# A change to a kernel

A Trainium2 kernel in Tile for eight cores. Each change is traced through the code before it is run; then its result is given, and at the end why.

## The inputs

From the reference program:

~~~python
kernel_name = 'mk_seq_preln_d2_jaxref_r4_ba83b3'
~~~

The reference program's inputs, by name, type and shape, before any split over the cores:

~~~text
L0_attn_x: bfloat16 [8, 512, 256]
L0_attn_Wq: bfloat16 [256, 256]
L0_attn_Aq: bfloat16 [256, 8]
L0_attn_Bq: bfloat16 [8, 256]
L0_attn_Wk: bfloat16 [256, 256]
L0_attn_Ak: bfloat16 [256, 8]
L0_attn_Bk: bfloat16 [8, 256]
L0_attn_Wv: bfloat16 [256, 256]
L0_attn_Av: bfloat16 [256, 8]
L0_attn_Bv: bfloat16 [8, 256]
L0_attn_Wp: bfloat16 [256, 256]
L0_ffn_gate_w: bfloat16 [8, 256]
L0_ffn_gate_bank: bfloat16 [8, 256, 512]
L0_ffn_up_bank: bfloat16 [8, 256, 512]
L0_ffn_down_bank: bfloat16 [8, 512, 256]
L1_attn_W_in: bfloat16 [3072, 256]
L1_attn_b_in: bfloat16 [3072]
L1_attn_W_out: bfloat16 [256, 1024]
L1_attn_b_out: bfloat16 [256]
L1_ffn_w_gate: bfloat16 [704, 256]
L1_ffn_w_up: bfloat16 [704, 256]
L1_ffn_w_down: bfloat16 [256, 704]
~~~

## The kernel

This version passes the check below.

~~~python
import numpy as np
from concourse import mybir
F32 = mybir.dt.float32
BF16 = mybir.dt.bfloat16
AF = mybir.ActivationFunctionType
ALU = mybir.AluOpType
AX = mybir.AxisListType
T = 512
NT = 4
D = 256
GR = 128
NG = 11
NSLOT = GR * NG
ALL8 = ("core_a", "core_b", "hbm")
def input_shard_spec():
    return {
        "L0_attn_x": (ALL8, None, None),
        "L1_attn_W_in": (ALL8, None),
        "L1_attn_W_out": (None, ALL8),
        "L1_ffn_w_gate": (ALL8, None),
        "L1_ffn_w_up": (ALL8, None),
        "L1_ffn_w_down": (ALL8, None),
    }
def _bf16_split(v, n):
    import ml_dtypes
    parts, rest = [], np.asarray(v, np.float64)
    for _ in range(n):
        p = rest.astype(np.float32).astype(ml_dtypes.bfloat16)
        parts.append(p)
        rest = rest - p.astype(np.float64)
    return parts
def _consts():
    import ml_dtypes
    bf = ml_dtypes.bfloat16
    start = 2.0 ** (-(2.0 ** (-(np.log2(16) - 3))))
    slopes = np.array([start * start**i for i in range(16)])
    kaug = np.zeros((128, 4, T), bf)
    qaug = np.zeros((128, 1), np.float32)
    j = np.arange(T)
    for h in range(16):
        g, p = divmod(h, 4)
        parts = _bf16_split(-slopes[h] * j, 3)
        for r in range(3):
            kaug[32 * p + 16 + r, g, :] = parts[r]
    for p in range(4):
        qaug[32 * p + 16 : 32 * p + 19, 0] = 1.0
    f = np.arange(32, dtype=np.float32) / 31.0
    theta = (10000.0**f).astype(np.float32)
    pos = np.arange(T, dtype=np.float32)[None, :] / theta[:, None]
    cos = np.tile(np.cos(pos), (4, 1)).astype(bf)
    sn = np.sin(pos)
    sin = np.concatenate([sn, -sn, sn, -sn], 0).astype(bf)
    ident = np.eye(128).astype(bf)
    mask = (np.arange(128)[None, :] >= np.arange(128)[:, None]).astype(bf)
    tri = (np.arange(128)[None, :] > np.arange(128)[:, None]).astype(bf)
    identf = np.eye(128).astype(np.float32)
    iota = np.tile(np.arange(NSLOT, dtype=np.uint16)[None, :], (128, 1))
    pidx = (np.arange(128)[:, None] + 128 * np.arange(NG)[None, :]).astype(np.float32)
    low = np.zeros((8, 8), np.float32)
    low[np.arange(8)[:, None] > np.arange(8)[None, :]] = 1.0
    sml = np.zeros((128, 8 + 64 + 16), np.float32)
    sml[:, 0:8] = np.arange(8, 0, -1)
    sml[:, 8:72] = low.reshape(1, 64)
    sml[:, 72:88] = np.arange(16)
    return dict(tri=tri, identf=identf, iota=iota, pidx=pidx, sml=sml, kaug=kaug, qaug=qaug, cos=cos, sin=sin, ident=ident, mask=mask)
def kernel(tc, ins, outs):
    import contextlib
    from concourse import bass
    nc = tc.nc
    out = outs[0]
    C = {k: nc.inline_tensor(v, name="cst_" + k) for k, v in _consts().items()}
    with contextlib.ExitStack() as es:
        P1 = es.enter_context(tc.sbuf_pool(name="p1", bufs=1))
        W2 = es.enter_context(tc.sbuf_pool(name="w2", bufs=2))
        W4 = es.enter_context(tc.sbuf_pool(name="w4", bufs=5))
        PB = es.enter_context(tc.psum_pool(name="pb", bufs=2))
        PS = es.enter_context(tc.psum_pool(name="ps", bufs=4))
        p0cm = tc.sbuf_pool(name="p0", bufs=1)
        P0 = p0cm.__enter__()
        def big(dt=F32, n=1024):
            return PB.tile([128, n], dt, name="pbig", tag="pbig")
        def small(shape=(128, 512), dt=F32):
            return PS.tile(list(shape), dt, name="psm", tag="psm")
        def cload(name, shape, dt, eng, pool=P1):
            t = pool.tile(shape, dt, name="c_" + name)
            eng.dma_start(out=t[:], in_=C[name][:])
            return t
        def sync_dep(a, b):
            tc.add_manual_dep(a.ins, b.ins.name, mybir.DependencyInfo(mybir.DependencyClass.Sync, mybir.DependencyReason.DATA), reason="order")
        xb = P0.tile([128, NT, D], BF16, name="xb")
        nc.sync.dma_start(out=xb[:], in_=ins["L0_attn_x"][0].rearrange("(t p) d -> p t d", p=128))
        ident = cload("ident", [128, 128], BF16, nc.scalar)
        wnat, anat, bnat = {}, {}, {}
        for n, eng in (("q", nc.sync), ("k", nc.scalar), ("v", nc.gpsimd)):
            wnat[n] = P0.tile([128, 2, D], BF16, name="wnat" + n)
            eng.dma_start(out=wnat[n][:], in_=ins["L0_attn_W" + n][:, :].rearrange("(c p) d -> p c d", p=128))
            anat[n] = P0.tile([128, 2, 8], BF16, name="anat" + n)
            eng.dma_start(out=anat[n][:], in_=ins["L0_attn_A" + n][:, :].rearrange("(c p) r -> p c r", p=128))
            bnat[n] = P0.tile([8, D], BF16, name="bnat" + n)
            eng.dma_start(out=bnat[n][:], in_=ins["L0_attn_B" + n][:, :])
        qaug = cload("qaug", [128, 1], F32, nc.sync)
        kaug = cload("kaug", [128, 4, T], BF16, nc.scalar, P0)
        mask = cload("mask", [128, 128], BF16, nc.sync)
        wp = P0.tile([128, 2, D], BF16, name="wp")
        nc.gpsimd.dma_start(out=wp[:], in_=ins["L0_attn_Wp"][:, :].rearrange("(c p) d -> p c d", p=128))
        gw = P0.tile([8, D], BF16, name="gw")
        nc.gpsimd.dma_start(out=gw[:], in_=ins["L0_ffn_gate_w"][:, :])
        win_s = P0.tile([128, 3, D], BF16, name="win_s")
        nc.gpsimd.dma_start(out=win_s[:], in_=ins["L1_attn_W_in"][:, :].rearrange("(c p) d -> p c d", p=128))
        wo_s = P0.tile([128, 2, 128], BF16, name="wo_s")
        nc.gpsimd.dma_start(out=wo_s[:], in_=ins["L1_attn_W_out"][:, :].rearrange("(c p) d -> p c d", p=128))
        NF = 512 + 704
        fw = P0.tile([88, NF], BF16, name="fw")
        nc.gpsimd.memset(fw[:, 512:1216], 1.0)
        nc.gpsimd.dma_start(out=fw[:, 0:256], in_=ins["L1_ffn_w_gate"][:, :])
        nc.gpsimd.dma_start(out=fw[:, 256:512], in_=ins["L1_ffn_w_up"][:, :])
        nc.gpsimd.dma_start(out=fw[0:32, 512:1216], in_=ins["L1_ffn_w_down"][:, :])
        tri = cload("tri", [128, 128], BF16, nc.sync)
        identf = cload("identf", [128, 128], F32, nc.sync, P0)
        iota = cload("iota", [128, NSLOT], mybir.dt.uint16, nc.sync, P0)
        pidx = cload("pidx", [128, NG], F32, nc.sync)
        sml = cload("sml", [128, 88], F32, nc.sync)
        cosT = cload("cos", [128, T], BF16, nc.sync)
        sinT = cload("sin", [128, T], BF16, nc.sync)
        brow = P1.tile([1, 2048], BF16, name="brow")
        nc.sync.dma_start(out=brow[:], in_=ins["L1_attn_b_in"][0:2048].unsqueeze(0))
        bv = P1.tile([128, 1024], BF16, name="bv")
        nc.sync.dma_start(out=bv[:], in_=ins["L1_attn_b_in"][2048:3072].unsqueeze(0).broadcast_to([128, 1024]))
        bo = P1.tile([128, D], BF16, name="bo")
        nc.sync.dma_start(out=bo[:], in_=ins["L1_attn_b_out"][:].unsqueeze(0).broadcast_to([128, D]))
        mhalf = P1.tile([128, 1], F32, name="mhalf")
        nc.vector.memset(mhalf[:], -0.5)
        ones = P1.tile([128, 128], BF16, name="ones")
        nc.vector.memset(ones[:], 1.0)
        gball = P1.tile([128, 8, 2, 512], BF16, name="gball", tag="m0")
        uball = P1.tile([128, 8, 2, 512], BF16, name="uball", tag="m1")
        dball = P1.tile([128, 8, 4, D], BF16, name="dball", tag="m2")
        x = P1.tile([128, NT, D], F32, name="x")
        nc.vector.tensor_copy(out=x[:], in_=xb[:])
        def ln_tile(t):
            st = W2.tile([128, 6], F32, name="st")
            mv = W2.tile([128, 2], F32, name="mv")
            nc.vector.bn_stats(out=st[:], in_=x[:, t, :])
            nc.vector.bn_aggr(out=mv[:], in_=st[:])
            rs = W2.tile([128, 1], F32, name="rs")
            nc.vector.tensor_scalar_add(rs[:], mv[:, 1:2], 1e-5)
            rstd = W2.tile([128, 1], F32, name="rstd")
            nc.gpsimd.tensor_tensor(out=rstd[:], in0=rs[:], in1=mhalf[:], op=ALU.pow)
            return mv, rstd
        def normalize(dst, t):
            mv, rstd = ln_tile(t)
            return nc.vector.tensor_scalar(out=dst, in0=x[:, t, :], scalar1=mv[:, 0:1], scalar2=rstd[:, 0:1], op0=ALU.subtract, op1=ALU.mult)
        def transposed(dst, src, eng):
            pt = small((128, 2, 128), BF16)
            for c in range(2):
                nc.tensor.transpose(pt[:, c, :], src[:, c * 128 : c * 128 + 128], ident[:])
            if eng is nc.scalar:
                return nc.scalar.copy(out=dst, in_=pt[:])
            return eng.tensor_copy(out=dst, in_=pt[:])
        xn = P0.tile([128, NT, D], BF16, name="xn", tag="xn")
        xT0 = P0.tile([128, 2, T], BF16, name="xT", tag="xT")
        for t in range(NT):
            normalize(xn[:, t, :], t)
            last = transposed(xT0[:, :, t * 128 : t * 128 + 128], xn[:, t, :], nc.scalar)
        wqk = {}
        for n in "qk":
            wqk[n] = P0.tile([128, 2, 16, 32], BF16, name="wT" + n)
            nc.gpsimd.memset(wqk[n][:], 0.0)
        wvT = P0.tile([128, 2, D], BF16, name="wTv")
        for n in "qkv":
            aT = P0.tile([8, D], BF16, name="aT" + n)
            pa = small((8, D), BF16)
            for c in range(2):
                nc.tensor.transpose(pa[:, c * 128 : (c + 1) * 128], anat[n][:, c, :], ident[:])
            nc.vector.tensor_scalar_mul(aT[:], pa[:], 2.0)
            pw = small((128, 2, D))
            for kc in range(2):
                for oc in range(2):
                    nc.tensor.matmul(pw[:, kc, oc * 128 : oc * 128 + 128], lhsT=wnat[n][:, oc, kc * 128 : kc * 128 + 128], rhs=ident[:], start=True, stop=False)
                    nc.tensor.matmul(pw[:, kc, oc * 128 : oc * 128 + 128], lhsT=bnat[n][:, kc * 128 : kc * 128 + 128], rhs=aT[:, oc * 128 : oc * 128 + 128], start=False, stop=True)
            if n == "v":
                nc.vector.tensor_copy(out=wvT[:], in_=pw[:])
            else:
                for kc in range(2):
                    nc.vector.tensor_copy(out=wqk[n][:, kc, :, 0:16], in_=pw[:, kc, :].rearrange("p (h e) -> p h e", e=16))
        wpT = P0.tile([128, 2, D], BF16, name="wpT")
        pp = small((128, 2, D), BF16)
        for g in range(2):
            for c in range(2):
                nc.tensor.transpose(pp[:, g, c * 128 : c * 128 + 128], wp[:, c, g * 128 : g * 128 + 128], ident[:])
        nc.vector.tensor_copy(out=wpT[:], in_=pp[:])
        gwT = P1.tile([128, 2, 8], BF16, name="gwT")
        pg = small((128, 2, 8), BF16)
        for c in range(2):
            nc.tensor.transpose(pg[:, c, :], gw[:, c * 128 : c * 128 + 128], ident[0:8, 0:8])
        nc.vector.tensor_copy(out=gwT[:], in_=pg[:])
        for e in range(0, 8, 2):
            for d_, nm in ((gball, "gate"), (uball, "up"), (dball, "down")):
                i_ = nc.sync.dma_start(out=d_[:, e : e + 2], in_=ins["L0_ffn_%s_bank" % nm][e : e + 2].rearrange("e (c p) h -> p e c h", p=128))
                sync_dep(i_, last)
        NPAIR = (4, 2, 1, 1)
        def attn_tile(t, score, pv, scale, mask_eng, prio=None):
            w = (t + 1) * 128
            for u in range(8 // NPAIR[t]):
                prs = range(u * NPAIR[t], (u + 1) * NPAIR[t])
                ps = big()
                for pi, pr in enumerate(prs):
                    for kb in range(t + 1):
                        for i in range(2):
                            o = i * 512 + pi * w + kb * 128
                            score(ps[:, o : o + 128], i, pr, kb)
                pt = W4.tile([128, 2, 512], BF16, name="pt", tag="pt")
                tot = NPAIR[t] * w
                nc.scalar.activation(out=pt[:, :, 0:tot], in_=ps[:].rearrange("p (i n) -> p i n", i=2)[:, :, 0:tot], func=AF.Exp, scale=scale)
                dg = pt[:, :, 0:tot].rearrange("p i (a n) -> p i a n", n=w)[:, :, :, t * 128 : w]
                mb = mask[:].unsqueeze(1).unsqueeze(1).broadcast_to([128, 2, NPAIR[t], 128])
                mask_eng.tensor_tensor(out=dg, in0=dg, in1=mb, op=ALU.mult)
                for pi, pr in enumerate(prs):
                    for i in range(2):
                        pv(pr, i, [(kb, pt[:, i, pi * w + kb * 128 : pi * w + kb * 128 + 128]) for kb in range(t + 1)])
        qT = P0.tile([128, 4, T], BF16, name="qT")
        kT = P0.tile([128, 4, T], BF16, name="kT")
        for g in range(4):
            pq = small()
            for kc in range(2):
                nc.tensor.matmul(pq[:], lhsT=wqk["q"][:, kc, 4 * g : 4 * g + 4, :].rearrange("p h e -> p (h e)"), rhs=xT0[:, kc, :], start=kc == 0, stop=kc == 1)
            nc.scalar.activation(out=qT[:, g, :], in_=pq[:], func=AF.Identity, bias=qaug[:, 0:1], scale=0.25)
            pk = small()
            for kc in range(2):
                nc.tensor.matmul(pk[:], lhsT=wqk["k"][:, kc, 4 * g : 4 * g + 4, :].rearrange("p h e -> p (h e)"), rhs=xT0[:, kc, :], start=kc == 0, stop=kc == 1)
            nc.vector.tensor_tensor(out=kT[:, g, :], in0=pk[:], in1=kaug[:, g, :], op=ALU.add)
        va = P0.tile([128, NT, 16, 17], BF16, name="va")
        nc.gpsimd.memset(va[:], 1.0)
        for t in range(NT):
            pv_ = small((128, D))
            for kc in range(2):
                nc.tensor.matmul(pv_[:], lhsT=xT0[:, kc, t * 128 : t * 128 + 128], rhs=wvT[:, kc, :], start=kc == 0, stop=kc == 1)
            nc.vector.tensor_copy(out=va[:, t, :, 0:16], in_=pv_[:].rearrange("p (h e) -> p h e", e=16))
        pay_a = [P0.tile([128, 384], BF16, name="pay_a%d" % kc) for kc in range(2)]
        pay_o = P0.tile([128, D], BF16, name="pay_o")
        pay_g = P0.tile([128, 2, 2, 88], BF16, name="pay_g")
        pay_d = P0.tile([88, 8, 32], BF16, name="pay_d")
        ev_a = [P1.tile([128, 8, 384], BF16, name="ev_a%d" % kc) for kc in range(2)]
        ev_o = P1.tile([128, 8, D], BF16, name="ev_o")
        ev_g = P1.tile([128, 8, 2, 2, 88], BF16, name="ev_g")
        ev_d = P1.tile([88, 8, 8, 32], BF16, name="ev_d")
        def quant(dst, src, parts, ncol, pool, tag, meng):
            nb = ncol // 16
            blk = lambda a: a.rearrange("p (b e) -> p b e", e=16)
            sc = pool.tile([parts, nb], F32, name="qsc", tag=tag + "sc")
            nc.vector.tensor_reduce(out=sc[:], in_=blk(src), axis=AX.X, op=ALU.max, apply_absolute_value=True)
            nc.vector.tensor_scalar(out=sc[:], in0=sc[:], scalar1=1.0 / 6.0, scalar2=1e-12, op0=ALU.mult, op1=ALU.max)
            ri = pool.tile([parts, nb], F32, name="qri", tag=tag + "ri")
            nc.vector.reciprocal(ri[:], sc[:])
            nc.vector.tensor_scalar(out=ri[:], in0=ri[:], scalar1=1.0 - 2.0**-22, scalar2=None, op0=ALU.mult)
            xs = pool.tile([parts, ncol], F32, name="qx", tag=tag + "x")
            meng.tensor_tensor(out=blk(xs[:]), in0=blk(src), in1=ri[:].unsqueeze(2).broadcast_to([parts, nb, 16]), op=ALU.mult)
            cc = pool.tile([parts, ncol], F32, name="qc", tag=tag + "c")
            nc.scalar.activation(out=cc[:], in_=xs[:], func=AF.Abs, scale=float(2**22))
            xr = pool.tile([parts, ncol], F32, name="qr", tag=tag + "r")
            nc.vector.scalar_tensor_tensor(out=xr[:], in0=cc[:], scalar=float(2**22), in1=xs[:], op0=ALU.max, op1=ALU.add)
            nc.vector.scalar_tensor_tensor(out=xs[:], in0=cc[:], scalar=float(2**22), in1=xr[:], op0=ALU.max, op1=ALU.subtract, reverse1=True)
            meng.tensor_tensor(out=blk(dst), in0=blk(xs[:]), in1=sc[:].unsqueeze(2).broadcast_to([parts, nb, 16]), op=ALU.mult)
        def prep_attn_weights():
            for kc in range(2):
                pw = small((128, 384), BF16)
                for c in range(3):
                    nc.tensor.transpose(pw[:, c * 128 : c * 128 + 128], win_s[:, c, kc * 128 : kc * 128 + 128], ident[:])
                nc.vector.tensor_copy(out=pay_a[kc][:], in_=pw[:])
            pw = small((128, D), BF16)
            for c in range(2):
                nc.tensor.transpose(pw[:, c * 128 : c * 128 + 128], wo_s[:, c, :], ident[:])
            nc.vector.tensor_copy(out=pay_o[:], in_=pw[:])
            with tc.collective(replica_groups=[list(range(8))], shared_outs=[ev_a[0][:], ev_a[1][:], ev_o[:]], sems=1) as cc:
                (recv,) = cc.sems
                for dst, src in ((ev_a[0][:], pay_a[0][:]), (ev_a[1][:], pay_a[1][:]), (ev_o[:], pay_o[:])):
                    cc.remote_dma_broadcast_einops(dst, src, remote_sem=recv, repeat="R p f -> S p R f")
                cc.wait_inc(recv, 48, acquire=[ev_a[0][:], ev_a[1][:], ev_o[:]])
        def prep_ffn_weights():
            fq = P0.tile([88, NF], BF16, name="fq")
            quant(fq[:], fw[:], 88, NF, P0, "wq", nc.gpsimd)
            pw = small((128, 4, 88), BF16)
            for m in range(2):
                for kc in range(2):
                    nc.tensor.transpose(pw[:, 2 * m + kc, :], fq[:, m * 256 + kc * 128 : m * 256 + kc * 128 + 128], ident[0:88, 0:88])
            nc.vector.tensor_copy(out=pay_g[:].rearrange("p m c f -> p (m c) f"), in_=pw[:])
            pw = small((88, 8, 32), BF16)
            for c in range(8):
                nc.tensor.transpose(pw[:, c, :], fq[0:32, 512 + c * 88 : 512 + c * 88 + 88], ident[0:32, 0:32])
            nc.vector.tensor_copy(out=pay_d[:], in_=pw[:])
            with tc.collective(replica_groups=[list(range(8))], shared_outs=[ev_g[:], ev_d[:]], sems=1) as cc:
                (recv,) = cc.sems
                fl = lambda t, s: t[:].rearrange(s)
                cc.remote_dma_broadcast_einops(fl(ev_g, "p r m c f -> p r (m c f)"), fl(pay_g, "p m c f -> p (m c f)"), remote_sem=recv, repeat="R p f -> S p R f")
                cc.remote_dma_broadcast_einops(fl(ev_d, "p r m c -> p r (m c)"), fl(pay_d, "p m c -> p (m c)"), remote_sem=recv, repeat="R p f -> S p R f")
                cc.wait_inc(recv, 32, acquire=[ev_g[:], ev_d[:]])
        xT1 = P0.tile([128, 2, T], BF16, name="xT1", tag="xT1")
        xn1 = P0.tile([128, NT, D], BF16, name="xn1", tag="xn1")
        pl = P0.tile([128, NT, 8], F32, name="lg")
        for t in range(NT):
            po = small((128, 16, 17))
            def score(ap, i, pr, kb, t=t):
                g, p = pr % 4, 32 * (2 * (pr // 4) + i)
                nc.tensor.matmul(ap, lhsT=kT[p : p + 32, g, kb * 128 : kb * 128 + 128], rhs=qT[p : p + 32, g, t * 128 : t * 128 + 128], start=True, stop=True)
            def pv(pr, i, blocks, po=po):
                h = 4 * (pr % 4) + 2 * (pr // 4) + i
                for kb, b in blocks:
                    nc.tensor.matmul(po[:, h, :], lhsT=b, rhs=va[:, kb, h, :], start=kb == 0, stop=kb == len(blocks) - 1)
            attn_tile(t, score, pv, 1.0, nc.vector)
            rc = W2.tile([128, 16], F32, name="rc")
            nc.vector.reciprocal(rc[:], po[:, :, 16])
            ot = W2.tile([128, D], BF16, name="ot")
            nc.vector.tensor_tensor(out=ot[:].rearrange("p (h e) -> p h e", e=16), in0=po[:, :, 0:16], in1=rc[:].unsqueeze(2).broadcast_to([128, 16, 16]), op=ALU.mult)
            oT = W2.tile([128, 2, 128], BF16, name="oT")
            transposed(oT[:], ot[:], nc.vector)
            py = small((128, D))
            for c in range(2):
                nc.tensor.matmul(py[:], lhsT=oT[:, c, :], rhs=wpT[:, c, :], start=c == 0, stop=c == 1)
            nc.vector.tensor_tensor(out=x[:, t, :], in0=x[:, t, :], in1=py[:], op=ALU.add)
            normalize(xn1[:, t, :], t)
            transposed(xT1[:, :, t * 128 : t * 128 + 128], xn1[:, t, :], nc.vector)
            pg = small((128, 8))
            for kc in range(2):
                nc.tensor.matmul(pg[:], lhsT=xT1[:, kc, t * 128 : t * 128 + 128], rhs=gwT[:, kc, :], start=kc == 0, stop=kc == 1)
            nc.vector.tensor_copy(out=pl[:, t, :], in_=pg[:])
        prep_attn_weights()
        prep_ffn_weights()
        b48 = lambda a: a.unsqueeze(2).broadcast_to([128, NT, 8])
        mx = P1.tile([128, NT], F32, name="mx")
        wt = P1.tile([128, NT, 8], F32, name="wt")
        oh = P1.tile([128, NT, 8], BF16, name="oh")
        nc.vector.tensor_reduce(out=mx[:], in_=pl[:], axis=AX.X, op=ALU.max)
        nc.vector.tensor_tensor(out=wt[:], in0=pl[:], in1=b48(mx[:]), op=ALU.is_ge)
        nc.vector.tensor_tensor(out=wt[:], in0=wt[:], in1=sml[:, 0:8].unsqueeze(1).broadcast_to([128, NT, 8]), op=ALU.mult)
        nc.vector.tensor_reduce(out=mx[:], in_=wt[:], axis=AX.X, op=ALU.max)
        nc.vector.tensor_tensor(out=oh[:], in0=wt[:], in1=b48(mx[:]), op=ALU.is_equal)
        pc = small((128, 8))
        for j in range(NT):
            nc.tensor.matmul(pc[:], lhsT=ones[:], rhs=oh[:, j, :], start=j == 0, stop=j == NT - 1)
        pr_ = small((128, NT, 8))
        for t in range(NT):
            for j in range(t + 1):
                nc.tensor.matmul(pr_[:, t, :], lhsT=(tri if j == t else ones)[:], rhs=oh[:, j, :], start=j == 0, stop=j == t)
        ntl = P1.tile([128, 8], F32, name="ntl")
        nc.vector.tensor_scalar(out=ntl[:], in0=pc[:], scalar1=1.0 / GR, scalar2=(GR - 1.0) / GR - 0.5 + 0.5 / GR, op0=ALU.mult, op1=ALU.add)
        nc.vector.tensor_scalar(out=ntl[:], in0=ntl[:], scalar1=float(2**23), scalar2=-float(2**23), op0=ALU.add, op1=ALU.add)
        pre = P0.tile([128, 8, 8], F32, name="pre")
        nc.vector.tensor_tensor(out=pre[:], in0=ntl[:].unsqueeze(1).broadcast_to([128, 8, 8]), in1=sml[:, 8:72].rearrange("p (a b) -> p a b", a=8), op=ALU.mult)
        st8 = P1.tile([128, 8], F32, name="st8")
        nc.vector.tensor_reduce(out=st8[:], in_=pre[:], axis=AX.X, op=ALU.add)
        st64 = P1.tile([128, 8], F32, name="st64")
        nc.vector.tensor_scalar_mul(st64[:], st8[:], float(GR))
        sv = P0.tile([128, NT, 8], F32, name="sv")
        nc.vector.tensor_tensor(out=sv[:], in0=pr_[:], in1=st64[:].unsqueeze(1).broadcast_to([128, NT, 8]), op=ALU.add)
        nc.vector.tensor_tensor(out=sv[:], in0=sv[:], in1=oh[:], op=ALU.mult)
        slot = P1.tile([128, NT], F32, name="slot")
        nc.vector.tensor_reduce(out=slot[:], in_=sv[:], axis=AX.X, op=ALU.add)
        gm = P0.tile([128, NT, NSLOT], BF16, name="gm")
        for t in range(NT):
            nc.vector.tensor_scalar(out=gm[:, t, :], in0=iota[:], scalar1=slot[:, t : t + 1], scalar2=None, op0=ALU.is_equal)
        inc = P1.tile([1, 8], F32, name="inc")
        nc.vector.tensor_tensor(out=inc[:], in0=st8[0:1, :], in1=ntl[0:1, :], op=ALU.add)
        cmp_ = P0.tile([1, 16, 8], F32, name="cmp")
        nc.vector.tensor_tensor(out=cmp_[:], in0=inc[:].unsqueeze(1).broadcast_to([1, 16, 8]), in1=sml[0:1, 72:88].unsqueeze(2).broadcast_to([1, 16, 8]), op=ALU.is_le)
        eid = P1.tile([1, 16], F32, name="eid")
        nc.vector.tensor_reduce(out=eid[:], in_=cmp_[:], axis=AX.X, op=ALU.add)
        eidi = P1.tile([1, 16], mybir.dt.int32, name="eidi")
        nc.vector.tensor_scalar(out=eidi[:], in0=eid[:], scalar1=7.0, scalar2=1024.0, op0=ALU.min, op1=ALU.mult)
        xg = P0.tile([128, 2, NSLOT], BF16, name="xg")
        for s0 in range(0, NSLOT, 512):
            n = min(512, NSLOT - s0)
            for kc in range(2):
                pgt = small((128, n))
                for t in range(NT):
                    nc.tensor.matmul(pgt[:], lhsT=xn1[:, t, kc * 128 : kc * 128 + 128], rhs=gm[:, t, s0 : s0 + n], start=t == 0, stop=t == NT - 1)
                if kc:
                    nc.scalar.copy(out=xg[:, kc, s0 : s0 + n], in_=pgt[:])
                else:
                    nc.vector.tensor_copy(out=xg[:, kc, s0 : s0 + n], in_=pgt[:])
        psl = small()
        for t in range(NT):
            nc.tensor.matmul(psl[:, t * 128 : t * 128 + 128], lhsT=slot[:, t : t + 1].broadcast_to([128, 128]), rhs=identf[:], start=True, stop=True)
        srow = P0.tile([128, T], mybir.dt.uint16, name="srow")
        nc.scalar.copy(out=srow[:], in_=psl[:])
        gt = P0.tile([128, NG, T], BF16, name="gt")
        for c in range(NG):
            nc.vector.tensor_scalar(out=gt[:, c, :], in0=srow[:], scalar1=pidx[:, c : c + 1], scalar2=None, op0=ALU.is_equal)
        y = P0.tile([128, NG, D], BF16, name="y")
        gbf = gball[:].rearrange("p e c h -> p (e c h)")
        ubf = uball[:].rearrange("p e c h -> p (e c h)")
        dbf = dball[:].rearrange("p e c h -> p (e c h)")
        for j in range(NG):
            off = nc.tensor.value_load(eidi[0:1, j : j + 1], min_val=0, max_val=7 * 1024)
            pa = big()
            for m, wb in ((0, gbf), (1, ubf)):
                for kc in range(2):
                    nc.tensor.matmul(pa[:, m * 512 : m * 512 + 512], lhsT=xg[:, kc, j * GR : j * GR + GR], rhs=wb[:, bass.ds(off + kc * 512, 512)], start=kc == 0, stop=kc == 1)
            sl = W2.tile([128, 512], BF16, name="sl")
            nc.scalar.activation(out=sl[:], in_=pa[:, 0:512], func=AF.Silu)
            hg = W2.tile([128, 512], BF16, name="hg")
            nc.vector.tensor_tensor(out=hg[:], in0=sl[:], in1=pa[:, 512:1024], op=ALU.mult)
            ph = small((128, 4, 128), BF16)
            for c in range(4):
                nc.tensor.transpose(ph[:, c, :], hg[:, c * 128 : c * 128 + 128], ident[:])
            hT = W2.tile([128, 4, 128], BF16, name="hT")
            nc.scalar.copy(out=hT[:], in_=ph[:])
            py = small((128, D))
            for c in range(4):
                nc.tensor.matmul(py[:], lhsT=hT[:, c, :], rhs=dbf[:, bass.ds(off + c * 256, 256)], start=c == 0, stop=c == 3)
            nc.vector.tensor_copy(out=y[:, j, :], in_=py[:])
        pX = big()
        for t in range(NT):
            for c in range(NG):
                nc.tensor.matmul(pX[:, t * D : t * D + D], lhsT=gt[:, c, t * 128 : t * 128 + 128], rhs=y[:, c, :], start=c == 0, stop=c == NG - 1)
            nc.vector.tensor_tensor(out=x[:, t, :], in0=x[:, t, :], in1=pX[:, t * D : t * D + D], op=ALU.add)
        p0cm.__exit__(None, None, None)
        L1 = es.enter_context(tc.sbuf_pool(name="l1", bufs=1, reuse_waits="tile"))
        L2 = es.enter_context(tc.sbuf_pool(name="l2", bufs=2, reuse_waits="tile"))
        evf = [ev_a[kc][:].rearrange("p r f -> p (r f)") for kc in range(2)]
        qk = P1.tile([128, NT, 16, 128], BF16, name="qk", tag="m0")
        sw = P1.tile([128, NT, 16, 128], BF16, name="sw", tag="m1")
        rq = P1.tile([128, NT, 16, 128], BF16, name="rq", tag="m2")
        vt = L1.tile([128, NT, 16, 65], BF16, name="vt")
        nc.gpsimd.memset(vt[:, :, :, 64:65], 1.0)
        ob = L1.tile([128, NT, D], BF16, name="ob")
        every = L1.tile([128, NT, 8, D], BF16, name="every")
        fin = [None] * NT
        for t in range(NT):
            ts_ = slice(t * 128, t * 128 + 128)
            xn2 = L2.tile([128, D], BF16, name="xn2")
            normalize(xn2[:], t)
            xT2 = L2.tile([128, 2, 128], BF16, name="xT2")
            transposed(xT2[:], xn2[:], nc.vector)
            nc.gpsimd.tensor_tensor(out=x[:, t, :], in0=x[:, t, :], in1=bo[:], op=ALU.add)
            for c4 in range(4):
                pq = small((128, 4, 128))
                for c in range(4):
                    cc_ = c4 * 4 + c
                    nc.tensor.matmul(pq[:, c, :], lhsT=brow[0:1, cc_ * 128 : cc_ * 128 + 128], rhs=ones[0:1, :], start=True, stop=False)
                    for kc in range(2):
                        nc.tensor.matmul(pq[:, c, :], lhsT=evf[kc][:, cc_ * 128 : cc_ * 128 + 128], rhs=xT2[:, kc, :], start=False, stop=kc == 1)
                nc.scalar.copy(out=qk[:, t, c4 * 4 : c4 * 4 + 4, :], in_=pq[:])
            for blk in range(4):
                src = (blk ^ 1) * 32
                nc.sync.dma_start(out=sw[blk * 32 : blk * 32 + 32, t], in_=qk[src : src + 32, t])
            t1 = L2.tile([128, 16, 128], BF16, name="t1")
            t2 = L2.tile([128, 16, 128], BF16, name="t2")
            cb = cosT[:, ts_].unsqueeze(1).broadcast_to([128, 16, 128])
            sb = sinT[:, ts_].unsqueeze(1).broadcast_to([128, 16, 128])
            nc.vector.tensor_tensor(out=t1[:], in0=qk[:, t], in1=sb, op=ALU.mult)
            nc.gpsimd.tensor_tensor(out=t2[:], in0=sw[:, t], in1=cb, op=ALU.mult)
            nc.vector.tensor_tensor(out=rq[:, t], in0=t1[:], in1=t2[:], op=ALU.add)
            for hf in range(2):
                pv_ = small()
                for kc in range(2):
                    nc.tensor.matmul(pv_[:], lhsT=xT2[:, kc, :], rhs=evf[kc][:, 2048 + hf * 512 : 2048 + hf * 512 + 512], start=kc == 0, stop=kc == 1)
                nc.vector.tensor_tensor(out=vt[:, t, hf * 8 : hf * 8 + 8, 0:64], in0=pv_[:].rearrange("p (h e) -> p h e", e=64), in1=bv[:, hf * 512 : hf * 512 + 512].rearrange("p (h e) -> p h e", e=64), op=ALU.add)
            ot = L2.tile([128, 1024], BF16, name="ot1")
            cur = {}
            def score(ap, i, pr, kb, t=t):
                p = 64 * i
                nc.tensor.matmul(ap, lhsT=rq[p : p + 64, kb, 8 + pr, :], rhs=rq[p : p + 64, t, pr, :], start=True, stop=True)
            def pv(pr, i, blocks, ot=ot, cur=cur):
                h = 2 * pr + i
                if h % 4 == 0:
                    cur["po"] = small((128, 4, 65))
                po = cur["po"]
                for kb, b in blocks:
                    nc.tensor.matmul(po[:, h % 4, :], lhsT=b, rhs=vt[:, kb, h, :], start=kb == 0, stop=kb == len(blocks) - 1)
                if h % 4 == 3:
                    rc = W2.tile([128, 4], F32, name="rc4")
                    nc.vector.reciprocal(rc[:], po[:, :, 64])
                    nc.vector.tensor_tensor(out=ot[:, (h - 3) * 64 : (h + 1) * 64].rearrange("p (h e) -> p h e", e=64), in0=po[:, :, 0:64], in1=rc[:].unsqueeze(2).broadcast_to([128, 4, 64]), op=ALU.mult)
            attn_tile(t, score, pv, 0.125, nc.vector)
            pt = small((128, 8, 128), BF16)
            for c in range(8):
                nc.tensor.transpose(pt[:, c, :], ot[:, c * 128 : c * 128 + 128], ident[:])
            oT = L2.tile([128, 8, 128], BF16, name="oT1")
            nc.vector.tensor_copy(out=oT[:], in_=pt[:])
            py = small((128, D))
            for c in range(8):
                nc.tensor.matmul(py[:], lhsT=oT[:, c, :], rhs=ev_o[:, c, :], start=c == 0, stop=c == 7)
            nc.vector.tensor_tensor(out=x[:, t, :], in0=x[:, t, :], in1=py[:], op=ALU.add)
            xn3 = L2.tile([128, D], F32, name="xnf")
            normalize(xn3[:], t)
            xq = L2.tile([128, D], BF16, name="xq")
            quant(xq[:], xn3[:], 128, D, L2, "fx", nc.vector if t == 3 else nc.gpsimd)
            xqT = L2.tile([128, 2, 128], BF16, name="xqT")
            transposed(xqT[:], xq[:], nc.vector)
            h = L2.tile([128, 704], F32, name="h")
            for hf in range(2):
                pa = [small((128, 352)) for _ in range(2)]
                for m in range(2):
                    for kc in range(2):
                        nc.tensor.matmul(pa[m][:], lhsT=xqT[:, kc, :], rhs=ev_g[:, hf * 4 : hf * 4 + 4, m, kc, :], start=kc == 0, stop=kc == 1)
                sg = L2.tile([128, 352], F32, name="sg")
                nc.scalar.activation(out=sg[:], in_=pa[0][:], func=AF.Tanh, scale=0.5)
                nc.vector.scalar_tensor_tensor(out=sg[:], in0=sg[:], scalar=1.0, in1=pa[0][:], op0=ALU.add, op1=ALU.mult)
                nc.vector.scalar_tensor_tensor(out=h[:, hf * 352 : hf * 352 + 352], in0=sg[:], scalar=0.5, in1=pa[1][:], op0=ALU.mult, op1=ALU.mult)
            hq = L2.tile([128, 704], BF16, name="hq")
            quant(hq[:], h[:], 128, 704, L2, "fh", nc.vector if t == 3 else nc.gpsimd)
            pt = small((88, 8, 128), BF16)
            for c in range(8):
                nc.tensor.transpose(pt[:, c, :], hq[:, c * 88 : c * 88 + 88], ident[:])
            hqT = L2.tile([88, 8, 128], BF16, name="hqT")
            nc.vector.tensor_copy(out=hqT[:], in_=pt[:])
            py = small((128, D))
            for c in range(8):
                nc.tensor.matmul(py[:], lhsT=hqT[:, c, :], rhs=ev_d[:, :, c, :], start=c == 0, stop=c == 7)
            nc.vector.tensor_tensor(out=ob[:, t, :], in0=x[:, t, :], in1=py[:], op=ALU.add)
        with tc.collective(replica_groups=[list(range(8))], shared_outs=[every[:]], sems=NT) as cc:
            for t in range(NT):
                cc.remote_dma_broadcast_einops(every[:, t], ob[:, t, :], remote_sem=cc.sems[t], repeat="R p f -> S p R f")
                cc.wait_inc(cc.sems[t], 16, acquire=[every[:, t]])
        for t in range(NT):
            (nc.sync if t % 2 else nc.scalar).dma_start(out=out[:, t * 128 : t * 128 + 128, :].rearrange("r p d -> p r d"), in_=every[:, t])
~~~

## The check

Each version is built for the chip and then run in the instruction-level simulator with its race detector on. The run must end, and the outputs must be finite and agree with the reference within bounds. A version can fail by a data race, a semaphore race, a deadlock, NaN or inf, wrong values, a read of memory that it has not written, or a refusal by the build. The simulator fills memory that was never written with NaN and refuses most reads of bytes that still belong to an earlier tile. Tile gives a tile its slot at its first write; tiles of one tag take their slots in the order in which the code first writes them, while other ready work may be reordered; a deadlock over slots is found when the kernel is built.

## Change 1, to the kernel above

~~~diff
--- before.py
+++ after.py
@@ -74,13 +74,17 @@
         W2 = es.enter_context(tc.sbuf_pool(name="w2", bufs=2))
         W4 = es.enter_context(tc.sbuf_pool(name="w4", bufs=5))
         PB = es.enter_context(tc.psum_pool(name="pb", bufs=2))
-        PS = es.enter_context(tc.psum_pool(name="ps", bufs=4))
+        PS = es.enter_context(tc.psum_pool(name="ps", bufs=1))
         p0cm = tc.sbuf_pool(name="p0", bufs=1)
         P0 = p0cm.__enter__()
         def big(dt=F32, n=1024):
             return PB.tile([128, n], dt, name="pbig", tag="pbig")
-        def small(shape=(128, 512), dt=F32):
-            return PS.tile(list(shape), dt, name="psm", tag="psm")
+        flip = [0]
+        def small(shape=(128, 512), dt=F32, tag="C"):
+            if tag == "C":
+                flip[0] ^= 1
+                tag = "C%d" % flip[0]
+            return PS.tile(list(shape), dt, name="ps" + tag, tag=tag)
         def cload(name, shape, dt, eng, pool=P1):
             t = pool.tile(shape, dt, name="c_" + name)
             eng.dma_start(out=t[:], in_=C[name][:])
@@ -137,21 +141,21 @@
         dball = P1.tile([128, 8, 4, D], BF16, name="dball", tag="m2")
         x = P1.tile([128, NT, D], F32, name="x")
         nc.vector.tensor_copy(out=x[:], in_=xb[:])
-        def ln_tile(t):
-            st = W2.tile([128, 6], F32, name="st")
-            mv = W2.tile([128, 2], F32, name="mv")
+        def ln_tile(t, tag):
+            st = W2.tile([128, 6], F32, name="st", tag="st" + tag)
+            mv = W2.tile([128, 2], F32, name="mv", tag="mv" + tag)
             nc.vector.bn_stats(out=st[:], in_=x[:, t, :])
             nc.vector.bn_aggr(out=mv[:], in_=st[:])
-            rs = W2.tile([128, 1], F32, name="rs")
+            rs = W2.tile([128, 1], F32, name="rs", tag="rs" + tag)
             nc.vector.tensor_scalar_add(rs[:], mv[:, 1:2], 1e-5)
-            rstd = W2.tile([128, 1], F32, name="rstd")
+            rstd = W2.tile([128, 1], F32, name="rstd", tag="rstd" + tag)
             nc.gpsimd.tensor_tensor(out=rstd[:], in0=rs[:], in1=mhalf[:], op=ALU.pow)
             return mv, rstd
-        def normalize(dst, t):
-            mv, rstd = ln_tile(t)
+        def normalize(dst, t, tag):
+            mv, rstd = ln_tile(t, tag)
             return nc.vector.tensor_scalar(out=dst, in0=x[:, t, :], scalar1=mv[:, 0:1], scalar2=rstd[:, 0:1], op0=ALU.subtract, op1=ALU.mult)
-        def transposed(dst, src, eng):
-            pt = small((128, 2, 128), BF16)
+        def transposed(dst, src, eng, tag="C"):
+            pt = small((128, 2, 128), BF16, tag)
             for c in range(2):
                 nc.tensor.transpose(pt[:, c, :], src[:, c * 128 : c * 128 + 128], ident[:])
             if eng is nc.scalar:
@@ -160,7 +164,7 @@
         xn = P0.tile([128, NT, D], BF16, name="xn", tag="xn")
         xT0 = P0.tile([128, 2, T], BF16, name="xT", tag="xT")
         for t in range(NT):
-            normalize(xn[:, t, :], t)
+            normalize(xn[:, t, :], t, "a")
             last = transposed(xT0[:, :, t * 128 : t * 128 + 128], xn[:, t, :], nc.scalar)
         wqk = {}
         for n in "qk":
@@ -263,11 +267,11 @@
             meng.tensor_tensor(out=blk(dst), in0=blk(xs[:]), in1=sc[:].unsqueeze(2).broadcast_to([parts, nb, 16]), op=ALU.mult)
         def prep_attn_weights():
             for kc in range(2):
-                pw = small((128, 384), BF16)
+                pw = small((128, 384), BF16, "B")
                 for c in range(3):
                     nc.tensor.transpose(pw[:, c * 128 : c * 128 + 128], win_s[:, c, kc * 128 : kc * 128 + 128], ident[:])
                 nc.vector.tensor_copy(out=pay_a[kc][:], in_=pw[:])
-            pw = small((128, D), BF16)
+            pw = small((128, D), BF16, "B")
             for c in range(2):
                 nc.tensor.transpose(pw[:, c * 128 : c * 128 + 128], wo_s[:, c, :], ident[:])
             nc.vector.tensor_copy(out=pay_o[:], in_=pw[:])
@@ -279,12 +283,12 @@
         def prep_ffn_weights():
             fq = P0.tile([88, NF], BF16, name="fq")
             quant(fq[:], fw[:], 88, NF, P0, "wq", nc.gpsimd)
-            pw = small((128, 4, 88), BF16)
+            pw = small((128, 4, 88), BF16, "B")
             for m in range(2):
                 for kc in range(2):
                     nc.tensor.transpose(pw[:, 2 * m + kc, :], fq[:, m * 256 + kc * 128 : m * 256 + kc * 128 + 128], ident[0:88, 0:88])
             nc.vector.tensor_copy(out=pay_g[:].rearrange("p m c f -> p (m c) f"), in_=pw[:])
-            pw = small((88, 8, 32), BF16)
+            pw = small((88, 8, 32), BF16, "B")
             for c in range(8):
                 nc.tensor.transpose(pw[:, c, :], fq[0:32, 512 + c * 88 : 512 + c * 88 + 88], ident[0:32, 0:32])
             nc.vector.tensor_copy(out=pay_d[:], in_=pw[:])
@@ -297,8 +301,9 @@
         xT1 = P0.tile([128, 2, T], BF16, name="xT1", tag="xT1")
         xn1 = P0.tile([128, NT, D], BF16, name="xn1", tag="xn1")
         pl = P0.tile([128, NT, 8], F32, name="lg")
-        for t in range(NT):
-            po = small((128, 16, 17))
+        ots = []
+        for t in range(NT):
+            po = small((128, 16, 17), tag="A")
             def score(ap, i, pr, kb, t=t):
                 g, p = pr % 4, 32 * (2 * (pr // 4) + i)
                 nc.tensor.matmul(ap, lhsT=kT[p : p + 32, g, kb * 128 : kb * 128 + 128], rhs=qT[p : p + 32, g, t * 128 : t * 128 + 128], start=True, stop=True)
@@ -309,15 +314,18 @@
             attn_tile(t, score, pv, 1.0, nc.vector)
             rc = W2.tile([128, 16], F32, name="rc")
             nc.vector.reciprocal(rc[:], po[:, :, 16])
-            ot = W2.tile([128, D], BF16, name="ot")
+            ot = W4.tile([128, D], BF16, name="ot", tag="ot0")
+            ots.append(ot)
             nc.vector.tensor_tensor(out=ot[:].rearrange("p (h e) -> p h e", e=16), in0=po[:, :, 0:16], in1=rc[:].unsqueeze(2).broadcast_to([128, 16, 16]), op=ALU.mult)
+        for t in range(NT):
+            ot = ots[t]
             oT = W2.tile([128, 2, 128], BF16, name="oT")
             transposed(oT[:], ot[:], nc.vector)
             py = small((128, D))
             for c in range(2):
                 nc.tensor.matmul(py[:], lhsT=oT[:, c, :], rhs=wpT[:, c, :], start=c == 0, stop=c == 1)
             nc.vector.tensor_tensor(out=x[:, t, :], in0=x[:, t, :], in1=py[:], op=ALU.add)
-            normalize(xn1[:, t, :], t)
+            normalize(xn1[:, t, :], t, "b")
             transposed(xT1[:, :, t * 128 : t * 128 + 128], xn1[:, t, :], nc.vector)
             pg = small((128, 8))
             for kc in range(2):
@@ -399,12 +407,12 @@
             nc.scalar.activation(out=sl[:], in_=pa[:, 0:512], func=AF.Silu)
             hg = W2.tile([128, 512], BF16, name="hg")
             nc.vector.tensor_tensor(out=hg[:], in0=sl[:], in1=pa[:, 512:1024], op=ALU.mult)
-            ph = small((128, 4, 128), BF16)
+            ph = small((128, 4, 128), BF16, "B")
             for c in range(4):
                 nc.tensor.transpose(ph[:, c, :], hg[:, c * 128 : c * 128 + 128], ident[:])
             hT = W2.tile([128, 4, 128], BF16, name="hT")
             nc.scalar.copy(out=hT[:], in_=ph[:])
-            py = small((128, D))
+            py = small((128, D), tag="A")
             for c in range(4):
                 nc.tensor.matmul(py[:], lhsT=hT[:, c, :], rhs=dbf[:, bass.ds(off + c * 256, 256)], start=c == 0, stop=c == 3)
             nc.vector.tensor_copy(out=y[:, j, :], in_=py[:])
@@ -415,6 +423,7 @@
             nc.vector.tensor_tensor(out=x[:, t, :], in0=x[:, t, :], in1=pX[:, t * D : t * D + D], op=ALU.add)
         p0cm.__exit__(None, None, None)
         L1 = es.enter_context(tc.sbuf_pool(name="l1", bufs=1, reuse_waits="tile"))
+        L4 = es.enter_context(tc.sbuf_pool(name="l4", bufs=4, reuse_waits="tile"))
         L2 = es.enter_context(tc.sbuf_pool(name="l2", bufs=2, reuse_waits="tile"))
         evf = [ev_a[kc][:].rearrange("p r f -> p (r f)") for kc in range(2)]
         qk = P1.tile([128, NT, 16, 128], BF16, name="qk", tag="m0")
@@ -424,16 +433,16 @@
         nc.gpsimd.memset(vt[:, :, :, 64:65], 1.0)
         ob = L1.tile([128, NT, D], BF16, name="ob")
         every = L1.tile([128, NT, 8, D], BF16, name="every")
-        fin = [None] * NT
+        ots = []
         for t in range(NT):
             ts_ = slice(t * 128, t * 128 + 128)
             xn2 = L2.tile([128, D], BF16, name="xn2")
-            normalize(xn2[:], t)
+            normalize(xn2[:], t, "c")
             xT2 = L2.tile([128, 2, 128], BF16, name="xT2")
-            transposed(xT2[:], xn2[:], nc.vector)
+            transposed(xT2[:], xn2[:], nc.vector, "B")
             nc.gpsimd.tensor_tensor(out=x[:, t, :], in0=x[:, t, :], in1=bo[:], op=ALU.add)
             for c4 in range(4):
-                pq = small((128, 4, 128))
+                pq = small((128, 4, 128), tag="B" if t or c4 % 2 else "C")
                 for c in range(4):
                     cc_ = c4 * 4 + c
                     nc.tensor.matmul(pq[:, c, :], lhsT=brow[0:1, cc_ * 128 : cc_ * 128 + 128], rhs=ones[0:1, :], start=True, stop=False)
@@ -451,11 +460,12 @@
             nc.gpsimd.tensor_tensor(out=t2[:], in0=sw[:, t], in1=cb, op=ALU.mult)
             nc.vector.tensor_tensor(out=rq[:, t], in0=t1[:], in1=t2[:], op=ALU.add)
             for hf in range(2):
-                pv_ = small()
+                pv_ = small(tag="B")
                 for kc in range(2):
                     nc.tensor.matmul(pv_[:], lhsT=xT2[:, kc, :], rhs=evf[kc][:, 2048 + hf * 512 : 2048 + hf * 512 + 512], start=kc == 0, stop=kc == 1)
                 nc.vector.tensor_tensor(out=vt[:, t, hf * 8 : hf * 8 + 8, 0:64], in0=pv_[:].rearrange("p (h e) -> p h e", e=64), in1=bv[:, hf * 512 : hf * 512 + 512].rearrange("p (h e) -> p h e", e=64), op=ALU.add)
-            ot = L2.tile([128, 1024], BF16, name="ot1")
+            ot = L4.tile([128, 1024], BF16, name="ot1")
+            ots.append(ot)
             cur = {}
             def score(ap, i, pr, kb, t=t):
                 p = 64 * i
@@ -463,7 +473,7 @@
             def pv(pr, i, blocks, ot=ot, cur=cur):
                 h = 2 * pr + i
                 if h % 4 == 0:
-                    cur["po"] = small((128, 4, 65))
+                    cur["po"] = small((128, 4, 65), tag="A")
                 po = cur["po"]
                 for kb, b in blocks:
                     nc.tensor.matmul(po[:, h % 4, :], lhsT=b, rhs=vt[:, kb, h, :], start=kb == 0, stop=kb == len(blocks) - 1)
@@ -472,6 +482,8 @@
                     nc.vector.reciprocal(rc[:], po[:, :, 64])
                     nc.vector.tensor_tensor(out=ot[:, (h - 3) * 64 : (h + 1) * 64].rearrange("p (h e) -> p h e", e=64), in0=po[:, :, 0:64], in1=rc[:].unsqueeze(2).broadcast_to([128, 4, 64]), op=ALU.mult)
             attn_tile(t, score, pv, 0.125, nc.vector)
+        for t in range(NT):
+            ot = ots[t]
             pt = small((128, 8, 128), BF16)
             for c in range(8):
                 nc.tensor.transpose(pt[:, c, :], ot[:, c * 128 : c * 128 + 128], ident[:])
@@ -482,7 +494,7 @@
                 nc.tensor.matmul(py[:], lhsT=oT[:, c, :], rhs=ev_o[:, c, :], start=c == 0, stop=c == 7)
             nc.vector.tensor_tensor(out=x[:, t, :], in0=x[:, t, :], in1=py[:], op=ALU.add)
             xn3 = L2.tile([128, D], F32, name="xnf")
-            normalize(xn3[:], t)
+            normalize(xn3[:], t, "d")
             xq = L2.tile([128, D], BF16, name="xq")
             quant(xq[:], xn3[:], 128, D, L2, "fx", nc.vector if t == 3 else nc.gpsimd)
             xqT = L2.tile([128, 2, 128], BF16, name="xqT")
~~~

### Trace

1. The diff in order:
 - Pool `ps` goes from `bufs=4` with one tag to `bufs=1` with tags C0, C1, A and B. `flip` alternates the C tags.
 - `ln_tile` and `normalize` take a suffix, so four W2 tags become sixteen (a, b, c, d).
 - `transposed` takes a PSUM tag.
 - The weight-prep tiles `pw` move to B.
 - The layer-0 attention loop is split. `po` takes A, and `ot` moves from W2 (2 slots) to W4 (5 slots, tag `ot0`), listed in `ots`.
 - In the expert loop `ph` takes B and `py` takes A.
 - A new pool `l4` (`bufs=4`) holds `ot1`. `fin` goes.
 - In layer 1, `xT2`, most `pq` and `pv_` take B, and `po` takes A. The loop is split after `attn_tile`.

2. PSUM room. `big` is 1024 fp32, 4096 B or 2 banks, and 2 slots make 4 banks. `ps` has four tags of one slot. The largest tiles are (128,512) fp32 and (128,8,128) bf16, 2048 B each, one bank. 4 + 4 = 8 banks, exactly what the Trainium skill's PSUM page gives. PSUM fits.

3. Could one slot per tag close a cycle? The C tags first.
 - In the setup loop over "qkv", `pa` and `pw` take opposite C tags. `pw` needs `aT`, which comes from `pa`, and `pa` needs no later tile.
 - In the split layer-0 loop, each trip makes `pt`, `py`, `pt`, `pg`, alternating C1/C0. Each is drained by a vector op before the second next one.
 - In the FFN half, `pa = [small((128, 352)) for _ in range(2)]` takes both C tags. Both are drained by the `scalar_tensor_tensor` writing `h`, and the next half's pair waits only for that. If both tiles had shared a tag, the pair would block, but two successive flips always differ.

4. Tags A and B.
 - Layer-0 `po` is released by the `ot` multiply. Trip t=1's `po` waits for that, and the multiply needs only trip 0's matmuls. Five `ot0` slots hold four tiles, so the second loop is never needed to free one. t=3 is the fourth.
 - In layer 1, h runs 0..15 in order, and `po` is opened at h%4==0 and drained at h%4==3. One A slot suffices: h=4's tile waits for the multiply after h=3.
 - B in code order is three attention-weight tiles, two FFN-weight tiles, eleven `ph`, then layer 1's. None needs a later B tile before its drain. For t=0, `pq` alternates C,B,C,B; for t=1 all four are B, each drained by `nc.scalar.copy`. No cycle appears.

5. Does moving the second half change values? For each t, `normalize(..., "c")` reads `x[:, t, :]`, then `bo` is added, and the second loop adds `py` to the same slice. The first loop of another t touches another slice. `rq` and `vt` for kb ≤ t are written before trip t's `attn_tile`. The lists `ots` keep the right tile, and four `l4` slots serve four `ot1` tiles. Order per slice is kept.

6. PSUM accumulation: every group opens with `start` at its first matmul, and a group in a shared bank ends before the next opens (`po[:, h, :]` runs kb inside h). The new tags alter no flag.

7. SBUF growth is small, but the passing total must be known. Sizes are bytes per partition, padded to 32.
 - P1: `gball`, `uball`, `dball` 49152; `ev_a` 12288, `ev_o` 4096, `ev_g` 5632, `ev_d` 4096; `x` 4096, `brow` 4096, `bv` 2048, `bo` 512, cos and sin 2048; `ident`, `mask`, `tri`, `ones` 1024; `sml` 352, `pidx` 64; `qaug`, `mhalf`, `gwT` 96; `wt` 128, `oh`, `eid`, `eidi` 192; `mx`, `ntl`, `st8`, `st64`, `slot`, `inc` 192. Sum 90112.
 - W2 before: (4·32 + 64 + 512 + 512 + 3·1024 + 32)·2 = 8640. After: (16·32 + 64 + 512 + 3072 + 32)·2 = 8384.
 - W4 before: 5·2048 = 10240. After: 10240 + 5·512 = 12800.

8. P0, open together with these.
 - Loads: `xb` 2048, `wnat` 3072, `anat` 96, `bnat` 1536, `kaug` 4096, `wp` 1024, `gw` 512, `win_s` 1536, `wo_s` 512, `fw` 2432, `identf` 512, `iota` 2816. Sum 20192.
 - Projections: `xn` and `xT` 4096, `wqk` 4096, `wvT` 1024, `aT` 1536, `wpT` 1024, `qT` and `kT` 8192, `va` 2176. Running 42336.
 - Payloads 1536 + 512 + 704 + 512; `fq` 2432; quant 2·320 + 3·4864 = 15232. Running 63264.
 - `xT1` and `xn1` 4096, `lg` 128, `pre` 256, `sv` 128, `gm` 11264, `cmp` 512, `xg` 5632, `srow` 1024, `gt` 11264, `y` 5632. Total 103200.

9. Does it fit?
 - Before: 90112 + 8640 + 10240 + 103200 = 212192.
 - After: 90112 + 8384 + 12800 + 103200 = 214496.
 - The Trainium skill's SBUF page gives 224 KiB less 16 KiB of descriptor scratch, 208 KiB = 212992. The passing code stays under by 800 B. The growth is 2560 − 256 = 2304 B, so the changed version exceeds it by 1504 B. That page says "≈208 KiB", so a slightly larger budget is conceivable.

10. After P0 closes: `l1` 26752, `l4` 8192, `l2` 2·33024 = 66048, total 100992, below P0's 103200. The later phase is not the peak.

11. Weighing. Tags, slots, values and accumulation close. The one fault that remains is space: `ot0` in the five-slot pool W4 takes 2560 B while P0 is open, over a margin of 800 B. It is schedule-independent and met at the build. The forecast is a refusal for SBUF space, with doubt only over the exact budget.

Verdict before the run: the build refuses it (chance of passing: 27 in 100).

### Result

The version was refused by the build.

~~~text
ValueError: Not enough space for pool "p0" with 100.78125 kb per partition, max_allocated=0 in MemoryType.SB. There was 99.15625 kb per partition left
Pool allocated at kernel.py:94
~~~

## Trying a fix

Steps 9 and 11 found this: "p0" needs 100.78125 kb (103200 B) and 99.15625 kb (101536 B) remain, so 1664 B are short. A repair must free that much. The dead `xn` slot in `p0` is exactly four `ot` tiles, so all 2560 B of `ot0` can go.

~~~diff
--- before.py
+++ after.py
@@ -302,5 +302,5 @@
         xn1 = P0.tile([128, NT, D], BF16, name="xn1", tag="xn1")
         pl = P0.tile([128, NT, 8], F32, name="lg")
-        ots = []
+        ota = P0.tile([128, NT, D], BF16, name="ota", tag="xn")
         for t in range(NT):
             po = small((128, 16, 17), tag="A")
@@ -315,11 +315,8 @@
             rc = W2.tile([128, 16], F32, name="rc")
             nc.vector.reciprocal(rc[:], po[:, :, 16])
-            ot = W4.tile([128, D], BF16, name="ot", tag="ot0")
-            ots.append(ot)
-            nc.vector.tensor_tensor(out=ot[:].rearrange("p (h e) -> p h e", e=16), in0=po[:, :, 0:16], in1=rc[:].unsqueeze(2).broadcast_to([128, 16, 16]), op=ALU.mult)
-        for t in range(NT):
-            ot = ots[t]
+            nc.vector.tensor_tensor(out=ota[:, t, :].rearrange("p (h e) -> p h e", e=16), in0=po[:, :, 0:16], in1=rc[:].unsqueeze(2).broadcast_to([128, 16, 16]), op=ALU.mult)
+        for t in range(NT):
             oT = W2.tile([128, 2, 128], BF16, name="oT")
-            transposed(oT[:], ot[:], nc.vector)
+            transposed(oT[:], ota[:, t, :], nc.vector)
             py = small((128, D))
             for c in range(2):
~~~

`p0` stays at 103200 B while W4 loses 2560 B, leaving 104096 B and a margin of 896 B. The later pools need 100992 B. `ota` waits only for the setup transposes of `xn`, which need nothing from attention, so no slot cycle arises, and each trip uses its own slice. The split loops remain. The doubt is a slot deadlock or race that the refusal hid in the single-slot PSUM tags. Chance of passing: 87 in 100.

The patched version passed the check.

The run confirms that the pools now fit and that no slot deadlock or race appears; the 896 B margin is arithmetic that it did not print. The patched version was not run on a chip. The patch cures the fault for the check. It keeps the split loops and the PSUM tags, and gives up only the separate `ot0` slots: `ota` must wait for the last transpose of `xn`, which the projections need before attention anyway.

## Why change 1 failed

An SBUF pool costs its slots times its padded tiles, and all pools open together share one budget. The removed W2 `ot` gives back 512 · 2 = 1024 B, and twelve more statistics tags take 12 · 32 · 2 = 768 B, so the net growth with `ot0` is 2304 B. Before the change 103840 B were left for `P0`, 640 B more than it needs. The `ps` retagging concerns PSUM and plays no part.

On a chip. The build refuses this version, so no program exists and nothing reaches a chip.

The trace in hindsight. The forecast was right. Steps 7 to 9 decided it: the `P0` total of step 8 matches the message exactly, and the growth in step 9 holds.

Step 9 is false at "stays under by 800 B" and "exceeds it by 1504 B": by the message the margin was 640 B and the shortage is 1664 B. Step 11 repeats the 800 B. The listed tiles beside `P0` recount to 111296 B, so 160 B of the page's 212992 B are not accounted for by the printed tiles; the message does not say why.

Step 3 is false at "Both are drained by the `scalar_tensor_tensor` writing `h`": `pa[0]` is last read by the one writing `sg`, and only `pa[1]` by the one writing `h`. One shared tag would also not have closed a cycle, because the reads of `pa[0]` need nothing from `pa[1]`; the second tile would only have waited. Its finding of no cycle stands, and the patched version, which keeps these tags, passed.

The doubt about a slightly larger budget is settled: there was less room.

To carry over. When a change moves a tile into a pool with more slots or splits tags in an SBUF pool, multiply by `bufs` and add every pool open at the same time in bytes: here 2304 B of growth met a margin of 640 B.
